# A change to a kernel

A Trainium2 kernel in Tile. Each change is traced through the code before it is run; then its result is given, and at the end why.

## The inputs

From the reference program:

~~~python
kernel_name = 'mk_conv_seq_d2_conv_nchw64_1c07f4'
~~~

The reference program's inputs, by name, type and shape:

~~~text
x: float32 [8, 64, 128, 128]
L0_conv_row_in_w: float32 [256, 64]
L0_conv_row_conv_w: float32 [128, 1, 4]
L0_conv_row_conv_b: float32 [128]
L0_conv_row_xp_w: float32 [36, 128]
L0_conv_row_dt_w: float32 [128, 4]
L0_conv_row_dt_b: float32 [128]
L0_conv_row_A_log: float32 [128, 16]
L0_conv_row_D: float32 [128]
L0_conv_row_out_w: float32 [64, 128]
L0_conv_col_in_w: float32 [256, 64]
L0_conv_col_conv_w: float32 [128, 1, 4]
L0_conv_col_conv_b: float32 [128]
L0_conv_col_xp_w: float32 [36, 128]
L0_conv_col_dt_w: float32 [128, 4]
L0_conv_col_dt_b: float32 [128]
L0_conv_col_A_log: float32 [128, 16]
L0_conv_col_D: float32 [128]
L0_conv_col_out_w: float32 [64, 128]
L0_conv_gn_w: float32 [64]
L0_conv_gn_b: float32 [64]
L1_conv_origin_weight: float32 [73728]
L1_conv_P_weight: float32 [40, 73728]
L1_conv_new_param: float32 [40]
L1_conv_bn1_gamma: float32 [64]
L1_conv_bn1_beta: float32 [64]
L1_conv_bn2_gamma: float32 [64]
L1_conv_bn2_beta: float32 [64]
~~~

## The kernel

This version passes the check below.

~~~python
from contextlib import ExitStack
import numpy as np
import concourse.bass as bass
import concourse.tile as tile
from concourse import mybir
from concourse._compat import with_exitstack
F32 = mybir.dt.float32
AF = mybir.ActivationFunctionType
ALU = mybir.AluOpType
PSUM = bass.MemoryType.PSUM
DRAM = bass.MemoryType.DRAM
P = 128
C = 64
W = 128
HH = W // 2
N = 512
SEQ = N // W
NCH = W // SEQ
NS = 16
NQ = 4
NG = 4
NTAP = 4
EPS = 1e-5
LAG = 4
GPS = (2, 5, 9, 12, 15)
@with_exitstack
def tile_mamba2d_then_resblock(ctx: ExitStack, tc: tile.TileContext, x, par, gn, p_w, o_w, new_p, bn, cst, out):
    nc = tc.nc
    B = x.shape[0]
    FREE = HH * W
    NT = FREE // N
    const = ctx.enter_context(tc.tile_pool(name="const", bufs=1))
    dram = ctx.enter_context(tc.tile_pool(name="dram", bufs=1, space=DRAM))
    x1_d = dram.tile([B, P, FREE], F32, name="x1_d")
    c1_d = dram.tile([B, P, FREE], F32, name="c1_d")
    c2_d = dram.tile([B, P, FREE], F32, name="c2_d")
    w2_d = dram.tile([P, 2, 3, P], F32, name="w2_d")
    st1_d = dram.tile([P, B, NT, 6], F32, name="st1_d")
    def load(shape, src, name):
        t = const.tile(shape, F32, name=name)
        nc.sync.dma_start(out=t, in_=src)
        return t
    gmat = load([P, P], cst["gmat"], "gmat")
    gnw = load([P, 1], gn[0], "gnw")
    gnb = load([P, 1], gn[1], "gnb")
    bnp = [load([P, 1], v, f"bn{i}") for i, v in enumerate(bn)]
    w1 = const.tile([P, 2, 3, P], F32, name="w1")
    fold = const.tile([P, 32], F32, name="fold")
    ident = load([P, P], cst["ident"], "ident")
    wt = []
    with tc.tile_pool(name="prep", bufs=2) as prep, tc.tile_pool(name="prep_ps", bufs=2, space=PSUM) as prep_ps:
        iv = ident.rearrange("p (c n) -> p n c", n=4)
        nc.vector.tensor_add(fold, iv[:, 0, :], iv[:, 1, :])
        nc.vector.tensor_add(fold, fold, iv[:, 2, :])
        nc.vector.tensor_add(fold, fold, iv[:, 3, :])
        for o, p in enumerate(par):
            inw = prep.tile([P, 2 * P], F32, name="inw")
            for hf in range(2):
                nc.sync.dma_start(out=inw[hf * C : (hf + 1) * C, :], in_=p["in_wT"])
            cw = prep.tile([P, NTAP, P], F32, name="cw")
            nc.scalar.dma_start(out=cw, in_=p["conv_wT"].partition_broadcast(P))
            wc = const.tile([P, 2, NTAP, P], F32, name=f"wc{o}")
            wz = const.tile([P, 2, P], F32, name=f"wz{o}")
            nc.vector.memset(wc, 0.0)
            nc.vector.memset(wz, 0.0)
            for hf in range(2):
                h = slice(hf * C, (hf + 1) * C)
                for j in range(NTAP):
                    nc.vector.tensor_mul(wc[h, hf, j, :], inw[h, 0:P], cw[h, j, :])
                nc.vector.tensor_copy(wz[h, hf, :], inw[h, P : 2 * P])
            xpr = prep.tile([4, P], F32, name="xpr")
            nc.sync.dma_start(out=xpr, in_=p["xp_w"][0:4, :])
            dtw = prep.tile([4, P], F32, name="dtw")
            nc.sync.dma_start(out=dtw, in_=p["dt_wT"])
            wd_ps = prep_ps.tile([P, P], F32, name="wd_ps")
            nc.tensor.matmul(wd_ps, xpr, dtw, start=True, stop=True)
            wd = const.tile([P, P], F32, name=f"wd{o}")
            nc.vector.tensor_copy(wd, wd_ps)
            xpT = const.tile([P, 4 + 2 * NS], F32, name=f"xpT{o}")
            nc.scalar.dma_start(out=xpT, in_=p["xp_wT"])
            wb = const.tile([P, NG, 32, 4], F32, name=f"wb{o}")
            for g in range(NG):
                nc.vector.tensor_copy(
                    wb[:, g], xpT[:, 4 + 4 * g : 8 + 4 * g].unsqueeze(1).to_broadcast([P, 32, 4])
                )
            A = const.tile([P, NQ, NG], F32, name=f"A{o}")
            av = p["A_log"].rearrange("(q c) (g n) -> q g c n", c=32, n=4)
            with nc.allow_non_contiguous_dma(reason="a few hundred elements, once"):
                for q in range(NQ):
                    for g in range(NG):
                        nc.scalar.dma_start(out=A[:, q, g : g + 1], in_=av[q, g].unsqueeze(2))
            nc.scalar.activation(A, A, AF.Exp)
            nc.vector.tensor_scalar(A, A, -1.0, None, ALU.mult)
            owT = prep.tile([P, C], F32, name="owT")
            nc.scalar.dma_start(out=owT, in_=p["out_wT"])
            wo = const.tile([P, 2, C], F32, name=f"wo{o}")
            for hf in range(2):
                nc.vector.tensor_scalar(wo[:, hf, :], owT, 0.25, None, ALU.mult)
            dcol = prep.tile([P, 1], F32, name="dcol")
            nc.sync.dma_start(out=dcol, in_=p["D"])
            dg = const.tile([P, P], F32, name=f"dg{o}")
            nc.vector.tensor_scalar(dg, ident, dcol, None, ALU.mult)
            wt.append(
                dict(
                    wc=wc, wz=wz, wd=wd, wb=wb.rearrange("p g c n -> p (g c n)"), wbc=xpT[:, 4:], A=A, wo=wo,
                    conv_b=load([P, 1], p["conv_b"], f"conv_b{o}"),
                    dt_b=load([P, 1], p["dt_b"], f"dt_b{o}"),
                    dg=dg,
                )
            )
        NPAR = p_w.shape[0]
        npb = prep.tile([P, NPAR], F32, name="npb", bufs=1)
        nc.sync.dma_start(out=npb, in_=new_p.partition_broadcast(P))
        osc = prep.tile([P, 1], F32, name="osc", bufs=1)
        nc.vector.memset(osc, 1.0)
        nc.vector.tensor_copy(osc[C:P, :], npb[C:P, NPAR - 1 : NPAR])
        wacc = prep.tile([P, 9, C], F32, name="wacc", bufs=1)
        wflat = wacc.rearrange("p k c -> p (k c)")
        nc.scalar.dma_start(out=wflat, in_=o_w)
        nc.vector.tensor_scalar(wflat, wflat, osc, None, ALU.mult)
        PB = 8
        for i0 in range(0, NPAR, PB):
            pt = prep.tile([P, PB, 9 * C], F32, name="pt")
            nc.sync.dma_start(out=pt, in_=p_w[i0 : i0 + PB].rearrange("i p f -> p i f"))
            for i in range(PB):
                nc.vector.scalar_tensor_tensor(
                    wflat, pt[:, i, :], npb[:, i0 + i : i0 + i + 1], wflat, ALU.mult, ALU.add
                )
        w2s = prep.tile([P, 2, 3, P], F32, name="w2s", bufs=1)
        for k, w in enumerate((w1, w2s)):
            nc.vector.memset(w, 0.0)
            for blk in range(2):
                for e in range(2):
                    for m in range(2):
                        kh = 2 * blk - e - m + 1
                        if 0 <= kh < 3:
                            nc.sync.dma_start(
                                out=w[e * C : (e + 1) * C, blk, :, m * C : (m + 1) * C],
                                in_=wacc[k * C : (k + 1) * C, 3 * kh : 3 * kh + 3, :],
                            )
        nc.sync.dma_start(out=w2_d, in_=w2s)
    def pooled(small, ps, mv, mat, tag):
        mean_ps, var_ps = ps
        nc.tensor.matmul(mean_ps, mat, mv[:, 0:1], start=True, stop=True)
        mean = small.tile([P, 1], F32, name=f"m_{tag}", tag="mean")
        nc.vector.tensor_copy(mean, mean_ps)
        dev = small.tile([P, 1], F32, name=f"d_{tag}", tag="dev")
        nc.vector.tensor_sub(dev, mv[:, 0:1], mean)
        v = small.tile([P, 1], F32, name=f"v_{tag}", tag="v")
        nc.vector.scalar_tensor_tensor(v, dev, dev, mv[:, 1:2], ALU.mult, ALU.add)
        nc.tensor.matmul(var_ps, mat, v, start=True, stop=True)
        ve = small.tile([P, 1], F32, name=f"ve_{tag}", tag="ve")
        nc.vector.tensor_scalar(ve, var_ps, EPS, None, ALU.add)
        sq = small.tile([P, 1], F32, name=f"sq_{tag}", tag="sq")
        nc.scalar.activation(sq, ve, AF.Sqrt)
        r = small.tile([P, 1], F32, name=f"r_{tag}", tag="r")
        nc.vector.reciprocal(r, sq)
        t = small.tile([P, 1], F32, name=f"t_{tag}", tag="t")
        nc.vector.tensor_mul(t, r, r)
        nc.vector.tensor_mul(t, t, ve)
        nc.vector.tensor_scalar(t, t, -0.5, 1.5, ALU.mult, ALU.add)
        nc.vector.tensor_mul(r, r, t)
        return mean, r
    def affine(small, mean, r, w, b, tag):
        s = small.tile([P, 1], F32, name=f"s_{tag}", tag="s")
        nc.vector.tensor_mul(s, r, w)
        t = small.tile([P, 1], F32, name=f"b_{tag}", tag="b")
        nc.vector.tensor_mul(t, mean, s)
        nc.vector.tensor_sub(t, b, t)
        return s, t
    with ExitStack() as st:
        big = st.enter_context(tc.tile_pool(name="big", bufs=1))
        rep = st.enter_context(tc.tile_pool(name="rep", bufs=2))
        unit = st.enter_context(tc.tile_pool(name="unit", bufs=8))
        work = st.enter_context(tc.tile_pool(name="work", bufs=2))
        small = st.enter_context(tc.tile_pool(name="small", bufs=2))
        scratch = st.enter_context(tc.tile_pool(name="scratch", bufs=2, space=DRAM))
        psa = st.enter_context(tc.tile_pool(name="psa", bufs=1, space=PSUM))
        psm = st.enter_context(tc.tile_pool(name="psm", bufs=1, space=PSUM))
        xt = big.tile([P, HH, W], F32, name="xt")
        xp = big.tile([P, HH, W], F32, name="xp")
        strips = []
        for k in range(2):
            strip = big.tile([P, SEQ + 1, W + 2], F32, name=f"strip{k}")
            nc.vector.memset(strip, 0.0)
            strips.append(strip)
        zeros = big.tile([P, 2, SEQ], F32, name="zeros")
        nc.vector.memset(zeros, 0.0)
        def load_image(b, k):
            rows = slice(k * (HH // 8), (k + 1) * (HH // 8))
            nc.sync.dma_start(out=xt[:, rows, :], in_=x[b].rearrange("p (h w) -> p h w", w=W)[:, rows, :])
        def project(ps, lhsT, g, s, start, stop):
            ps = ps.rearrange("p (q t) -> p q t", t=W)
            if g["o"] == 0:
                hf, r = divmod(SEQ * g["i"], HH)
                lo, hi = max(s, 0), W + min(s, 0)
                nc.tensor.matmul(
                    ps[:, :, lo:hi], lhsT[hf], xt[:, r : r + SEQ, lo - s : hi - s], start=start, stop=stop
                )
                return
            for hf in range(2):
                lo, hi = max(hf * HH + s, 0), min((hf + 1) * HH + s, W)
                nc.tensor.matmul(
                    ps[:, :, lo:hi], lhsT[hf], g["xc"][:, :, lo - s - hf * HH : hi - s - hf * HH],
                    start=start and hf == 0, stop=stop and hf == 1, skip_group_check=True,
                )
        def prepare(g, before):
            w = wt[g["o"]]
            if g["o"] == 1:
                g["xc"] = work.tile([P, SEQ, HH], F32, name="xc", bufs=1)
                i = SEQ * g["i"]
                nc.scalar.copy(g["xc"], xt.rearrange("p h w -> p w h")[:, i : i + SEQ, :])
            yield
            cp = psm.tile([P, 2, N], F32, name="cp", tag="pt")
            for d in range(2):
                for s in range(NTAP):
                    j = NTAP - 1 - s
                    project(
                        cp[:, d, :], [w["wc"][:, 0, j, :], w["wc"][:, 1, j, :]], g,
                        s if d == 0 else -s, s == 0, s == NTAP - 1,
                    )
                    if s % 2:
                        yield
            u = work.tile([P, 2, N], F32, name="u")
            nc.scalar.activation(u, cp, AF.Silu, bias=w["conv_b"])
            if before is not None:
                nc.scalar.activation(before["sz"], before["sz"], AF.Silu)
            g["u"] = u
            yield
            dp = psm.tile([P, 2, N], F32, name="dp", tag="pt")
            for d in range(2):
                nc.tensor.matmul(dp[:, d, :], w["wd"], u[:, d, :], start=True, stop=True)
            yield
            bp = psa.tile([P, N], F32, name="bp", tag="b")
            for d in range(2):
                nc.tensor.matmul(
                    bp[2 * NS * d : 2 * NS * (d + 1), :], w["wbc"], u[:, d, :], start=True, stop=True,
                    skip_group_check=True,
                )
            bc = work.tile([4 * NS, N], F32, name="bc", tag="tok", bufs=3)
            nc.scalar.copy(bc, bp[0 : 4 * NS, :])
            bd = scratch.tile([2 * NS, 2, N], F32, name="bd")
            nc.sync.dma_start(out=bd.rearrange("n d t -> d n t"), in_=bc)
            g["bd"] = bd
            yield
            nc.scalar.activation(dp, dp, AF.Softplus, bias=w["dt_b"])
            yield
            dd = g["dd"] = scratch.tile([2, 2, 32, NQ, N], F32, name="dd")
            def keep(k, v):
                for q in range(NQ):
                    nc.sync.dma_start(
                        out=dd[k, :, :, q, :].rearrange("d c t -> c d t"), in_=v[32 * q : 32 * (q + 1)]
                    )
            du = work.tile([P, 2, N], F32, name="du", tag="nat")
            nc.vector.tensor_mul(du, dp, u)
            dl = work.tile([P, 2, N], F32, name="dl", tag="nat")
            nc.scalar.copy(dl, dp)
            keep(1, du)
            keep(0, dl)
            yield
            replicate(g, 0, 0)
            yield
            replicate(g, 1, 0)
            yield
            replicate(g, 0, 1)
            yield
            zp = psa.tile([P, N], F32, name="zp", tag="b")
            project(zp, [w["wz"][:, 0, :], w["wz"][:, 1, :]], g, 0, True, True)
            g["sz"] = work.tile([P, N], F32, name="sz")
            nc.scalar.copy(g["sz"], zp)
            replicate(g, 1, 1)
            yield
        def replicate(g, half, d):
            for k, what in enumerate(("dl", "du")):
                t = rep.tile([P, 2, N], F32, name=what, bufs=5)
                src = g["dd"][k, d, :, 2 * half : 2 * half + 2, :].rearrange("c q t -> c (q t)")
                nc.sync.dma_start(
                    out=t.rearrange("p q t -> p (q t)"), in_=src.unsqueeze(1).to_broadcast([32, 4, 2 * N])
                )
                g[what, half, d] = t
        def where(r):
            ng, k = divmod(r, 4)
            return k % 2, ng, k // 2
        def c_rows(g, r):
            half, ng, d = where(r)
            t = rep.tile([P, N], F32, name="c", bufs=5)
            src = g["bd"][NS + 4 * ng : NS + 4 * ng + 4, d, :]
            nc.sync.dma_start(out=t, in_=src.partition_broadcast(32))
            g["c", ng, d] = t
        def b_tile(g, r):
            half, ng, d = where(r)
            t = rep.tile([P, N], F32, name="bt", bufs=3)
            nc.sync.dma_start(out=t, in_=g["bd"][4 * ng : 4 * ng + 4, d, :].partition_broadcast(32))
            g["bt", r] = t
        def b_rows(g, r):
            half, ng, d = where(r)
            pb = psa.tile([P, N], F32, name="pb", tag="b")
            nc.tensor.matmul(pb, wt[g["o"]]["wb"][:, P * ng : P * (ng + 1)], g["u"][:, d, :], start=True, stop=True)
            g["pb"] = pb
        def decay(g, r):
            half, ng, d = where(r)
            dA = g["dA", r] = psa.tile([P, 2, SEQ, W], F32, name=f"dA{half}")
            t, edge = (slice(1, W), 0) if d == 0 else (slice(0, W - 1), W - 1)
            nc.scalar.copy(dA[:, :, :, edge], zeros)
            dl = g["dl", half, d].rearrange("p q (s t) -> p q s t", t=W)
            for j in range(2):
                nc.scalar.activation(
                    dA[:, j, :, t], dl[:, j, :, t], AF.Exp, scale=wt[g["o"]]["A"][:, 2 * half + j, ng : ng + 1]
                )
        def drive(g, r):
            half, ng, d = where(r)
            s = unit.tile([P, 2, N], F32, name="s")
            engine, b = (nc.gpsimd, g.pop(("bt", r))) if r in GPS else (nc.vector, g["pb"])
            engine.tensor_mul(s, g["du", half, d], b.unsqueeze(1).to_broadcast([P, 2, N]))
            g["s", r] = s
        def scan(g, r):
            half, ng, d = where(r)
            a = g.pop(("dA", r)).rearrange("p j s t -> p (j s t)")
            s = g["s", r].rearrange("p j t -> p (j t)")
            if d == 0:
                nc.vector.tensor_tensor_scan(s, a, s, 0.0, ALU.mult, ALU.add)
            else:
                nc.vector.tensor_tensor_scan(s[:, ::-1], a[:, ::-1], s[:, ::-1], 0.0, ALU.mult, ALU.add)
        def weigh(g, r):
            half, ng, d = where(r)
            s, c = g["s", r], g["c", ng, d]
            nc.gpsimd.tensor_mul(s, s, c.unsqueeze(1).to_broadcast([P, 2, N]))
        def skip(g):
            g["yp"] = psa.tile([P, N], F32, name="yp")
            for d in range(2):
                nc.tensor.matmul(
                    g["yp"], wt[g["o"]]["dg"], g["u"][:, d, :], start=d == 0, stop=False, skip_group_check=True
                )
        def add_up(g, r):
            for half in range(2):
                s = g.pop(("s", r + half))
                for j in range(2):
                    q = 2 * half + j
                    nc.tensor.matmul(
                        g["yp"][32 * q : 32 * (q + 1), :], fold, s[:, j, :], start=False, stop=r == UN - 2,
                        skip_group_check=True,
                    )
        def gate(g):
            g["y"] = work.tile([P, N], F32, name="y", tag="tok", bufs=3)
            nc.vector.tensor_mul(g["y"], g["yp"], g["sz"])
        def emit(g):
            o, i, w = g["o"], g["i"], wt[g["o"]]
            op = psm.tile([P, 2, N], F32, name="op", tag="pt")[:, 0, :]
            nc.tensor.matmul(op, w["wo"].rearrange("p h c -> p (h c)"), g["y"], start=True, stop=o == 0)
            o3 = op.rearrange("p (q t) -> p q t", t=W)
            if o == 1:
                v = xp[:, :, SEQ * i : SEQ * (i + 1)].rearrange("p h w -> p w h")
                nc.tensor.matmul(
                    o3.rearrange("p q (f h) -> p q f h", f=2), ident, v.unsqueeze(2).to_broadcast([P, SEQ, 2, HH]),
                    start=False, stop=True,
                )
            yield
            if o == 0:
                hf, r = divmod(SEQ * i, HH)
                hs = slice(hf * C, (hf + 1) * C)
                nc.scalar.copy(xp[hs, r : r + SEQ, :], o3[hs])
            else:
                for hf in range(2):
                    hs = slice(hf * C, (hf + 1) * C)
                    v = xp[hs, :, SEQ * i : SEQ * (i + 1)].rearrange("p h w -> p w h")
                    nc.scalar.copy(v, o3[hs, :, hf * HH : (hf + 1) * HH])
                yield
                if i == 0:
                    stats[g["b"]] = small.tile([P, NCH, 6], F32, name="gst", bufs=1)
                nc.vector.bn_stats(stats[g["b"]][:, i, :], xp[:, :, SEQ * i : SEQ * (i + 1)])
            yield
        def normalize(b, stt):
            xf = xp.rearrange("p h w -> p (h w)")
            mv = small.tile([P, 2], F32, name="gmv")
            nc.vector.bn_aggr(mv, stt)
            ps = psm.tile([P, 2, N], F32, name="gps", tag="pt")
            mean, r = pooled(small, [ps[:, j, 0:1] for j in range(2)], mv, gmat, "gn")
            s, t = affine(small, mean, r, gnw, gnb, "gn")
            yield
            for k in range(NT):
                c = slice(N * k, N * (k + 1))
                nc.scalar.activation(xf[:, c], xf[:, c], AF.Silu, bias=t, scale=s)
                xr = work.tile([P, N], F32, name="xr", tag="tok", bufs=3)
                nc.sync.dma_start(out=xr, in_=x[b][:, c])
                yield
                nc.gpsimd.tensor_add(xr, xr, xf[:, c])
                nc.sync.dma_start(out=x1_d[b][:, c], in_=xr)
                yield
        def strip_of(b, t, k):
            x1 = x1_d[b].rearrange("p (h w) -> p h w", w=W)
            strip = strips[k % 2]
            for e in range(2):
                es = slice(e * C, (e + 1) * C)
                rows = [2 * SEQ * t + 2 * j - e for j in range(SEQ + 1)]
                for hf in range(2):
                    js = [j for j, r in enumerate(rows) if hf * HH <= r < (hf + 1) * HH]
                    if js:
                        r = rows[js[0]] - hf * HH
                        nc.sync.dma_start(
                            out=strip[es, js[0] : js[-1] + 1, 1 : W + 1],
                            in_=x1[hf * C : (hf + 1) * C, r : r + 2 * len(js) - 1 : 2, :],
                        )
                if rows[0] < 0:
                    nc.vector.memset(strip[es, 0, :], 0.0)
                if rows[-1] >= W:
                    nc.vector.memset(strip[es, SEQ, :], 0.0)
        def conv1(b):
            order = [0, 1, 9, 2, 10, 3, 11, 4, 12, 5, 13, 6, 14, 7, 15, 8]
            strip_of(b, order[0], 0)
            strip_of(b, order[1], 1)
            st1 = small.tile([P, NT, 6], F32, name="st1", bufs=1)
            yield
            for k, t in enumerate(order):
                ps = psm.tile([P, 2, N], F32, name="cps", tag="pt")[:, 0, :]
                for kw in range(3):
                    for blk in range(2):
                        nc.tensor.matmul(
                            ps.rearrange("p (r w) -> p r w", w=W), w1[:, blk, kw, :],
                            strips[k % 2][:, blk : blk + SEQ, kw : kw + W],
                            start=(kw == 0 and blk == 0), stop=(kw == 2 and blk == 1),
                        )
                    yield
                cs = work.tile([P, N], F32, name="cs", tag="tok", bufs=3)
                nc.scalar.copy(cs, ps)
                nc.sync.dma_start(out=c1_d[b][:, t * N : (t + 1) * N], in_=cs)
                yield
                nc.vector.bn_stats(st1[:, t, :], cs)
                if k + 2 < NT:
                    strip_of(b, order[k + 2], k + 2)
                if k == NT - 1:
                    nc.sync.dma_start(out=st1_d[:, b], in_=st1)
                yield
        UN = 4 * NG
        PER = 2 * NCH
        PREP = range(14)
        OUT = 10
        NORM = (5, 7)
        CONV = (14, 15, 0, 1, 2)
        LOAD = (2, 4, 6, 8)
        gs = [dict(b=b, o=o, i=i) for b in range(B) for o in range(2) for i in range(NCH)]
        total = UN * len(gs)
        stats = {}
        pieces, norm, conv3, output = (iter(()) for _ in range(4))
        def at(s):
            return gs[s // UN], s % UN
        def fetch(s):
            for k in range(10):
                r = (s + k) % UN
                if 0 <= s + k < total and r in GPS and k == {GPS[0]: 9, GPS[1]: 4}.get(r, 7):
                    b_tile(*at(s + k))
                if 0 <= s + k < total and r % 2 == 0 and k == {0: 7, 4: 4}.get(r, 5):
                    c_rows(*at(s + k))
        def ahead(r):
            return 2 if r == GPS[0] else 3
        with tc.manual_schedule():
            for k in range(8):
                load_image(0, k)
            for _ in prepare(gs[0], None):
                pass
            for s in range(-9, 0):
                fetch(s)
            decay(*at(0))
            b_rows(*at(0))
            drive(*at(0))
            for s in range(total + UN):
                n, r = divmod(s, UN)
                live = n < len(gs)
                prev = gs[n - 1] if n else None
                if r == 0:
                    for _ in pieces:
                        pass
                    pieces = prepare(gs[n + 1], gs[n]) if n + 1 < len(gs) else iter(())
                if s + 1 < total:
                    decay(*at(s + 1))
                    if (s + 1) % UN not in GPS:
                        drive(*at(s + 1))
                for k in (2, 3):
                    if s + k < total and (s + k) % UN in GPS and ahead((s + k) % UN) == k:
                        drive(*at(s + k))
                if live:
                    scan(*at(s))
                    weigh(*at(s))
                if r == LAG - 1 and prev:
                    gate(prev)
                if s == total - 1:
                    nc.scalar.activation(gs[n]["sz"], gs[n]["sz"], AF.Silu)
                if s % 2 == 0 and s + 2 < total:
                    b_rows(*at(s + 2))
                if r in CONV and n % PER > 6 or r >= CONV[0] and n % PER == 6:
                    next(conv3, None)
                if r in PREP:
                    next(pieces, None)
                if r == LAG and live:
                    skip(gs[n])
                if s % 2 == 0 and LAG <= s < total + LAG:
                    add_up(*at(s - LAG))
                if r in NORM and n % PER:
                    next(norm, None)
                fetch(s)
                if r == CONV[-1] and n % PER == 6:
                    next(conv3, None)
                if r in LOAD and live and n % PER >= PER - 2 and gs[n]["b"] + 1 < B:
                    load_image(gs[n]["b"] + 1, LOAD.index(r) + 4 * (n % 2))
                if r == OUT and prev:
                    output = emit(prev)
                    next(output)
                elif r == OUT + 1:
                    next(output, None)
                elif r == OUT + 2:
                    next(output, None)
                    if n % PER == 0 and prev:
                        for _ in conv3:
                            pass
                        norm = normalize(prev["b"], stats.pop(prev["b"]))
                        next(norm)
                        conv3 = conv1(prev["b"])
            for _ in range(2 * 5):
                next(norm)
            next(conv3)
            for _ in range(NT):
                for _ in range(2):
                    next(norm, None)
                for _ in range(5):
                    next(conv3)
    with ExitStack() as st:
        big = st.enter_context(tc.tile_pool(name="big2", bufs=1))
        stage = st.enter_context(tc.tile_pool(name="stage", bufs=3))
        small = st.enter_context(tc.tile_pool(name="small2", bufs=1))
        psm = st.enter_context(tc.tile_pool(name="psm2", bufs=1, space=PSUM))
        psw = st.enter_context(tc.tile_pool(name="psw2", bufs=3, space=PSUM))
        w2 = big.tile([P, 2, 3, P], F32, name="w2")
        nc.sync.dma_start(out=w2, in_=w2_d)
        bmat = small.tile([P, P], F32, name="bmat")
        nc.sync.dma_start(out=bmat, in_=cst["bmat"])
        st1 = small.tile([P, B, NT, 6], F32, name="st1")
        nc.sync.dma_start(out=st1, in_=st1_d)
        mv = small.tile([P, 2], F32, name="mv1")
        nc.vector.bn_aggr(mv, st1.rearrange("p b t s -> p (b t s)"))
        pps = psm.tile([P, 4], F32, name="pps")
        mean, r = pooled(small, [pps[:, 0:1], pps[:, 1:2]], mv, bmat, "bn1")
        s, t = affine(small, mean, r, bnp[0], bnp[1], "bn1")
        xps = []
        for k in range(2):
            xp = big.tile([P, HH + 1, W + 2], F32, name=f"xp{k}")
            nc.vector.memset(xp, 0.0)
            xps.append(xp)
        st2 = small.tile([P, B, NT, 6], F32, name="st2")
        RB = HH // 4
        for b in range(B):
            xp = xps[b % 2]
            cb = c1_d[b].rearrange("p (h w) -> p h w", w=W)
            for k in range(0, HH + 1, RB):
                ct = stage.tile([P, RB, W], F32, name="ct")
                for e in range(2):
                    es = slice(e * C, (e + 1) * C)
                    lo, hi = max(k, e), min(k + RB, HH + e)
                    if lo < hi:
                        nc.scalar.dma_start(out=ct[es, lo - k : hi - k, :], in_=cb[es, lo - e : hi - e, :])
                        if k == 0 or k == HH:
                            nc.scalar.activation(
                                xp[es, lo:hi, 1 : W + 1], ct[es, lo - k : hi - k, :], AF.Relu, bias=t[es], scale=s[es]
                            )
                if 0 < k < HH:
                    nc.scalar.activation(xp[:, k : k + RB, 1 : W + 1], ct, AF.Relu, bias=t, scale=s)
            c2v = c2_d[b].rearrange("(v c) (j e w) -> v c j e w", c=C, e=2, w=W)
            for k in range(0, NT, 2):
                ps = psw.tile([P, 2, N], F32, name="cps")
                for j in range(2):
                    for kw in range(3):
                        for blk in range(2):
                            r = SEQ * (k + j) + blk
                            nc.tensor.matmul(
                                ps[:, j, :].rearrange("p (r w) -> p r w", w=W), w2[:, blk, kw, :],
                                xp[:, r : r + SEQ, kw : kw + W],
                                start=(kw == 0 and blk == 0), stop=(kw == 2 and blk == 1),
                            )
                    nc.vector.bn_stats(st2[:, b, k + j, :], ps[:, j, :])
                cs = stage.tile([P, 2 * N], F32, name="cs")
                nc.scalar.copy(cs, ps.rearrange("p j n -> p (j n)"))
                hf, j0 = divmod(SEQ * k, HH // 2)
                for e in range(2):
                    nc.sync.dma_start(
                        out=c2v[hf, :, j0 : j0 + 2 * SEQ, e, :],
                        in_=cs[e * C : (e + 1) * C].rearrange("p (j w) -> p j w", w=W),
                    )
        mv2 = small.tile([P, 2], F32, name="mv2")
        nc.vector.bn_aggr(mv2, st2.rearrange("p b t s -> p (b t s)"))
        mean, r = pooled(small, [pps[:, 2:3], pps[:, 3:4]], mv2, bmat, "bn2")
        s, t = affine(small, mean, r, bnp[2], bnp[3], "bn2")
        CH = 2048
        for b in range(B):
            for k in range(0, FREE, CH):
                cc = stage.tile([P, CH], F32, name="cc")
                nc.sync.dma_start(out=cc, in_=c2_d[b, :, k : k + CH])
                xx = stage.tile([P, CH], F32, name="xx")
                nc.scalar.dma_start(out=xx, in_=x1_d[b, :, k : k + CH])
                nc.vector.scalar_tensor_tensor(cc, cc, s, xx, ALU.mult, ALU.add)
                nc.scalar.activation(cc, cc, AF.Relu, bias=t)
                nc.gpsimd.dma_start(out=out[b, :, k : k + CH], in_=cc)
def _constants():
    p = np.arange(P)
    sel = np.zeros((4, 2 * NS, 2 * NS), np.float32)
    sel[[0, 2, 3]] = np.eye(2 * NS)
    c = p % C
    gmat = np.where(c[:, None] // 16 == c[None, :] // 16, 1.0 / 32, 0.0).astype(np.float32)
    bmat = np.where(c[:, None] == c[None, :], 0.5, 0.0).astype(np.float32)
    return {"sel": sel.reshape(P, 2 * NS), "ident": np.eye(P, dtype=np.float32), "gmat": gmat, "bmat": bmat}
def kernel(**inputs):
    import concourse.bacc as bacc
    from concourse.bass_utils import run_bass_kernel_spmd as run
    inputs = {k: np.asarray(v) for k, v in inputs.items()}
    nc = bacc.Bacc("TRN2", target_bir_lowering=False, num_devices=1)
    arrays = {}
    def give(name, a):
        a = np.ascontiguousarray(a)
        arrays[name] = a
        return nc.dram_tensor(name, a.shape, mybir.dt.from_np(a.dtype), kind="ExternalInput").ap()
    def twice(v):
        return np.concatenate([v, v]).reshape(P, 1)
    x = inputs["x"]
    B = x.shape[0]
    xh = give("x_h", x.reshape(B, C, 2, HH, W).transpose(0, 2, 1, 3, 4).reshape(B, P, HH * W))
    par = []
    for o in ("row", "col"):
        g = {k: inputs[f"L0_conv_{o}_{k}"] for k in ("in_w", "conv_w", "conv_b", "xp_w", "dt_w", "dt_b", "A_log", "D", "out_w")}
        laid = {
            "in_wT": g["in_w"].T,
            "conv_wT": g["conv_w"][:, 0, :].T,
            "conv_b": g["conv_b"].reshape(P, 1),
            "xp_w": g["xp_w"],
            "xp_wT": g["xp_w"].T,
            "dt_wT": g["dt_w"].T,
            "dt_b": g["dt_b"].reshape(P, 1),
            "A_log": g["A_log"],
            "D": g["D"].reshape(P, 1),
            "out_wT": g["out_w"].T,
        }
        par.append({k: give(f"{o}_{k}", v) for k, v in laid.items()})
    gn = [give(f"gn_{k}", twice(inputs[f"L0_conv_gn_{k}"])) for k in ("w", "b")]
    pw = inputs["L1_conv_P_weight"]
    p_w = give("p_w", pw.reshape(-1, 2, C, C, 9).transpose(0, 1, 3, 4, 2).reshape(-1, P, 9 * C))
    o_w = give("o_w", inputs["L1_conv_origin_weight"].reshape(2, C, C, 9).transpose(0, 2, 3, 1).reshape(P, 9 * C))
    new_p = give("new_p", inputs["L1_conv_new_param"])
    bn = [give(f"{k}", twice(inputs[f"L1_conv_{k}"])) for k in ("bn1_gamma", "bn1_beta", "bn2_gamma", "bn2_beta")]
    cst = {k: give(f"cst_{k}", v) for k, v in _constants().items()}
    out = nc.dram_tensor("out_0", (B, P, HH * W), F32, kind="ExternalOutput").ap()
    with tile.TileContext(nc) as tc:
        tile_mamba2d_then_resblock(tc, xh, par, gn, p_w, o_w, new_p, bn, cst, out)
    r = run(nc, [arrays], core_ids=[0])
    got = r.results[0]["out_0"]
    return np.ascontiguousarray(got.reshape(B, 2, C, HH, W).transpose(0, 2, 1, 3, 4).reshape(B, C, W, W))
~~~

## The check

Each version is built for the chip and then run in the instruction-level simulator with its race detector on. The run must end, and the outputs must be finite and agree with the reference within bounds. A version can fail by a data race, a semaphore race, a deadlock, NaN or inf, wrong values, a read of memory that it has not written, or a refusal by the build. The simulator fills memory that was never written with NaN and refuses most reads of bytes that still belong to an earlier tile. Tile gives a tile its slot at its first write; tiles of one tag take their slots in the order in which the code first writes them, while other ready work may be reordered; a deadlock over slots is found when the kernel is built.

## Change 1, to the kernel above

~~~diff
--- before.py
+++ after.py
@@ -21,6 +21,7 @@
 NG = 4
 NTAP = 4
 EPS = 1e-5
+FAR = 1e18
 LAG = 4
 GPS = (2, 5, 9, 12, 15)
 @with_exitstack
@@ -90,7 +91,7 @@
                     for g in range(NG):
                         nc.scalar.dma_start(out=A[:, q, g : g + 1], in_=av[q, g].unsqueeze(2))
             nc.scalar.activation(A, A, AF.Exp)
-            nc.vector.tensor_scalar(A, A, -1.0, None, ALU.mult)
+            nc.vector.tensor_scalar(A, A, -1.0, -1e-16, ALU.mult, ALU.min)
             owT = prep.tile([P, C], F32, name="owT")
             nc.scalar.dma_start(out=owT, in_=p["out_wT"])
             wo = const.tile([P, 2, C], F32, name=f"wo{o}")
@@ -184,8 +185,8 @@
             strip = big.tile([P, SEQ + 1, W + 2], F32, name=f"strip{k}")
             nc.vector.memset(strip, 0.0)
             strips.append(strip)
-        zeros = big.tile([P, 2, SEQ], F32, name="zeros")
-        nc.vector.memset(zeros, 0.0)
+        far = big.tile([P, SEQ], F32, name="far")
+        nc.vector.memset(far, FAR)
         def load_image(b, k):
             rows = slice(k * (HH // 8), (k + 1) * (HH // 8))
             nc.sync.dma_start(out=xt[:, rows, :], in_=x[b].rearrange("p (h w) -> p h w", w=W)[:, rows, :])
@@ -255,6 +256,8 @@
             nc.vector.tensor_mul(du, dp, u)
             dl = work.tile([P, 2, N], F32, name="dl", tag="nat")
             nc.scalar.copy(dl, dp)
+            for d, edge in enumerate((0, W - 1)):
+                nc.scalar.copy(dl[:, d, :].rearrange("p (s t) -> p s t", t=W)[:, :, edge], far)
             keep(1, du)
             keep(0, dl)
             yield
@@ -299,13 +302,10 @@
             g["pb"] = pb
         def decay(g, r):
             half, ng, d = where(r)
-            dA = g["dA", r] = psa.tile([P, 2, SEQ, W], F32, name=f"dA{half}")
-            t, edge = (slice(1, W), 0) if d == 0 else (slice(0, W - 1), W - 1)
-            nc.scalar.copy(dA[:, :, :, edge], zeros)
-            dl = g["dl", half, d].rearrange("p q (s t) -> p q s t", t=W)
+            dA = g["dA", r] = psa.tile([P, 2, N], F32, name=f"dA{half}")
             for j in range(2):
                 nc.scalar.activation(
-                    dA[:, j, :, t], dl[:, j, :, t], AF.Exp, scale=wt[g["o"]]["A"][:, 2 * half + j, ng : ng + 1]
+                    dA[:, j, :], g["dl", half, d][:, j, :], AF.Exp, scale=wt[g["o"]]["A"][:, 2 * half + j, ng : ng + 1]
                 )
         def drive(g, r):
             half, ng, d = where(r)
@@ -315,7 +315,7 @@
             g["s", r] = s
         def scan(g, r):
             half, ng, d = where(r)
-            a = g.pop(("dA", r)).rearrange("p j s t -> p (j s t)")
+            a = g.pop(("dA", r)).rearrange("p j t -> p (j t)")
             s = g["s", r].rearrange("p j t -> p (j t)")
             if d == 0:
                 nc.vector.tensor_tensor_scan(s, a, s, 0.0, ALU.mult, ALU.add)
~~~

### Trace

1. The hunks, in order.
- `FAR = 1e18`: a new constant.
- `tensor_scalar(A, A, -1.0, -1e-16, ALU.mult, ALU.min)`: `A` (SBUF, `const`, [128, 4, 4]) becomes min(−exp(A_log), −1e-16).
- `zeros` [128, 2, 4] becomes `far` [128, 4] in pool `big`, memset to 1e18.
- `prepare`: two ScalarE copies of `far` into `dl` (tag `nat`, [128, 2, 512]), before `keep`.
- `decay`: `dA` (PSUM, `psa`, tags `dA0`/`dA1`) is reshaped to [128, 2, 512]; the edge copy goes; `Exp` covers all 512 columns.
- `scan`: the rearrange follows the new shape.

2. The clamp on `A`. Two fp32 immediates, SBUF in place, on VectorE. `pooled` already uses the two-op form with `-0.5, 1.5`; only `ALU.min` is new, and min is among the VectorE operations the Trainium skill lists in "ScalarE: Activation LUTs". Does the clamp move interior values? It acts only where exp(A_log) < 1e-16, that is A_log < −36.8. There exp(dl·A) is 1.0 in fp32 with or without the clamp for any dl of ordinary size. Interior decays are unchanged.

3. `far`. Its only writer is `nc.vector.memset(far, FAR)`, all 4 columns on all 128 partitions, before the first `prepare`. 1e18 is far below the fp32 maximum of about 3.4e38. Both uses of `zeros` (the memset and the copy in `decay`) are removed, so no stale name remains. The tile shrinks from 32 to 16 bytes per partition, so no space sum is needed.

4. The edge writes. `enumerate((0, W - 1))` gives (d=0, edge=0) and (d=1, edge=127). The output `dl[:, d, :].rearrange("p (s t) -> p s t", t=W)[:, :, edge]` has shape [128, 4], step 128 elements, matching `far`.
- d=0: columns 0, 128, 256, 384 of `dl[:, 0, :]`.
- d=1: columns 127, 255, 383, 511 of `dl[:, 1, :]`, flat 639 to 1023, inside the 1024-element row.
The neighbour before is `nc.scalar.copy(dl, dp)`, which writes the same bytes on the same engine. Could the full copy land after the edge copy? Both are tracked accesses to the tile `dl`, a write after write for which Tile places the dependency; no manual semaphore is involved. The reader after is `keep(0, dl)`, four DMAs of `v[32*q : 32*(q+1)]`, written after both edge copies, so they depend on them. The first write of `dl` is still the full copy, so the slot order in tag `nat` (du, then dl, 2 slots) is as before.

5. Does 1e18 leak into the drive term? `nc.vector.tensor_mul(du, dp, u)` reads `dp` in PSUM, not `dl`, and `dp` is never touched by the new copies. `keep(1, du)` stores plane 1 of `dd`, `keep(0, dl)` plane 0. In `replicate`, `enumerate(("dl", "du"))` reads plane 0 as `dl` and plane 1 as `du`. The only reader of `g["dl", half, d]` is `decay`, which confines the large value to the `Exp` input.

6. Does the edge arrive at the right column? `keep` writes `dd[k, :, :, q, :].rearrange("d c t -> c d t")`, so `dd[0, d, c, q, t] = dl[32q+c, d, t]`. `replicate` reads `dd[0, d, :, 2*half : 2*half+2, :]` as `c (q t)`, broadcast 4 times over partitions. The tile `g["dl", half, d][:, j, t]` thus holds direction d, quarter 2·half+j, column t. By `where`:
- r=0: half 0, ng 0, d 0; edges at t = 0, 128, 256, 384 for j = 0 and 1.
- r=6: half 0, ng 1, d 1; edges at t = 127, 255, 383, 511.
- r=15: half 1, ng 3, d 1; the same four columns.
The old code zeroed `dA[:, :, :, edge]` with edge 0 for d=0 and 127 for d=1, for both j and all four s. The positions coincide.

7. The value at the edge. The argument is 1e18·A. With A ≤ −1e-16 it is at most about −100, and exp(−100) ≈ 3.7e-44, a subnormal or zero. For an ordinary A such as −1 or −16 it is −1e18 or −1.6e19, finite, and the exponential is 0. Can the product overflow? It needs |A| > 3.4e20, A_log > 47; the drawn values are not printed. Even then the product is −inf, and the Trainium skill, "ScalarE: Activation LUTs", gives exp of −Inf as 0; a NaN needs 0·inf, and A is nonzero by the clamp. For large finite negative arguments that page says the profile stage clamps out-of-range inputs, without a figure for −1e18, and it warns that exp is not exact; an error of some hundred ULP on a result near 0 is of no weight. No positive argument arises, as A < 0 and `far` > 0.

8. The scan. `p j t -> p (j t)` gives the same flat order of 1024 elements as `p (j s t)`. For d=0, state = a·state + s resets at flat 0, 128, …, 896, including 512, where j changes. For d=1 the reversed walk starts at 1023 and resets at 895, …, 511, …, 127. At each reset the carried state is finite and is multiplied by at most 3.7e-44, so the leak between sequences vanishes in fp32.

9. The removed copy in `decay`. It was the first write of `dA`, and carried the wait for the slot of tag `dA{half}` (1 buffer, released after the scan two steps earlier). The first write is now the `Exp` for j=0, on the same engine at the same place in the code, so the slot wait moves to it together with its wait on the replicate DMA. Is every byte written before the scan? j=0 writes columns 0 to 511 (first bank, 2048 bytes), j=1 the second bank: all 4096 bytes. The PSUM count holds: `dA0` 2, `dA1` 2, `b` 1, `yp` 1, `pt` 2, total 8 banks. Successive steps alternate half (r=0 `dA0`, r=1 `dA1`, r=2 `dA0`), so ScalarE writes one pair of banks while VectorE scans the other.

10. Deadlock under `manual_schedule`. The two added ScalarE copies wait only on the memset of `far` and on `copy(dl, dp)`, both earlier in program order. They take no slot, so they cannot close a cycle. The `Exp` now also reads the edge columns of the replicated tile, which the replicate DMA fills over its whole 2·512 width.

11. Weighing. The shapes agree, every new read has an earlier writer, the slot order stands, and the reset columns match the old zeros. The riskiest new access is the `Exp` over columns holding 1e18; it is closed by `nc.vector.tensor_scalar(A, A, -1.0, -1e-16, ALU.mult, ALU.min)`, which keeps the argument at −100 or below, and by `du` being formed from `dp`. The remaining doubt is how the simulator treats an `Exp` argument of order −1e18, which the Trainium skill does not say. The version is expected to pass.

Verdict before the run: it passes the check (chance of passing: 90 in 100).

### Result

The version passed the check. It also gave the right result on a Trainium2 chip.

## Why change 1 passed

A near version produced NaN or inf:

~~~text
NonfiniteError: dt.float32@dl_378_set:[[1024, 128], [1, 512]]_scaled_and_biased has 384 nonfinite elements, 0.5859375%
~~~

From that version to this one:

~~~diff
--- before.py
+++ after.py
@@ -22,5 +22,5 @@
 NTAP = 4
 EPS = 1e-5
-FAR = 3e38
+FAR = 1e18
 LAG = 4
 GPS = (2, 5, 9, 12, 15)
@@ -92,5 +92,5 @@
                         nc.scalar.dma_start(out=A[:, q, g : g + 1], in_=av[q, g].unsqueeze(2))
             nc.scalar.activation(A, A, AF.Exp)
-            nc.vector.tensor_scalar(A, A, -1.0, -1e-36, ALU.mult, ALU.min)
+            nc.vector.tensor_scalar(A, A, -1.0, -1e-16, ALU.mult, ALU.min)
             owT = prep.tile([P, C], F32, name="owT")
             nc.scalar.dma_start(out=owT, in_=p["out_wT"])
~~~

The weak place is the `Exp` in `decay`, which now covers the reset columns holding `FAR` and forms `FAR`·A before the lookup. Two bounds from the code decide the case: the product must stay finite in fp32, below about 3.4e38, and must be negative enough for the decay to vanish.

`FAR = 1e18` holds the first bound up to |A| ≈ 3.4e20. The clamp `ALU.min` with `-1e-16` holds the second, since 1e18 · 1e-16 = 100 gives exp(−100) ≈ 3.7e-44.

The near version had `FAR = 3e38` with `-1e-36`: its product at the clamp was −300, but it overflowed once |A| > 1.13. The message names the `scaled_and_biased` value of a `dl` operand of 128 × 512 elements, of which 384 (0.586 %) are nonfinite. Each partition has four edge columns, so 384 = 96 × 4. Likely this is `ng` 0, with three of every four partitions above 1.13; the values of `A_log` are not printed.

The rule comes from the message: the simulator refuses a nonfinite argument inside the activation. The Trainium skill, "ScalarE: Activation LUTs", gives exp of −Inf as 0, so that overflow would likely be harmless on a chip (not run).

The trace in hindsight. Step 7 decided it: the argument lies between about −100 and a finite negative value, and overflow needs |A| > 3.4e20, A_log > 47 (ln 3.4e20 ≈ 47.3). One clause of step 7 is false for the check, the one that treats an overflow to −inf as harmless; the other steps hold.

Step 7 rested on unprinted `A_log` values, and its fallback that a −inf product gives 0 holds for the chip's table only; the near version shows that the check refuses such a product. Step 11 credited the clamp and the forming of `du` from `dp`, and left out the size of `FAR`. The clamp bounds only the weak side; the size of `FAR` bounds the overflow side.

The pass settles the doubt of step 11 about a very large negative `Exp` argument in the simulator, and the chip run settles it for these inputs.

To carry over. When a large sentinel replaces an explicit zero by passing through `Exp` with a per-partition scale, multiply it by both the smallest and the largest scale: the first product must drive the result to nearly zero, and the second must stay finite in fp32, because the check refuses a nonfinite scaled argument.
